# A change to a kernel

A Trainium2 kernel in Tile for eight cores. Each change is traced through the code before it is run; then its result is given, and at the end why.

## The inputs

From the reference program:

~~~python
kernel_name = 'mk_adj_resnorm_d2_adj_r2_90cfc2'
~~~

The reference program's inputs, by name, type and shape, before any split over the cores:

~~~text
x: bfloat16 [4096, 128]
adj: bfloat16 [4096, 4096]
L0_gnn_x2: bfloat16 [4096, 128]
L0_gnn_eps1: bfloat16 [1]
L0_gnn_eps2: bfloat16 [1]
L0_gnn_W1: bfloat16 [3, 128, 128]
L0_gnn_b1: bfloat16 [3, 128]
L0_gnn_W2: bfloat16 [3, 128, 128]
L0_gnn_b2: bfloat16 [3, 128]
L0_gnn_Wm: bfloat16 [128, 256]
L0_gnn_bm: bfloat16 [128]
L1_gnn_gcn_w: bfloat16 [128, 128]
L1_gnn_gcn_b: bfloat16 [128]
L1_gnn_ln_g: bfloat16 [128]
L1_gnn_ln_b: bfloat16 [128]
L1_gnn_w_in: bfloat16 [128, 512]
L1_gnn_conv_w: bfloat16 [256, 4]
L1_gnn_conv_b: bfloat16 [256]
L1_gnn_w_xp: bfloat16 [256, 40]
L1_gnn_w_dt: bfloat16 [8, 256]
L1_gnn_b_dt: bfloat16 [256]
L1_gnn_A_log: bfloat16 [256, 16]
L1_gnn_D_skip: bfloat16 [256]
L1_gnn_w_out: bfloat16 [256, 128]
~~~

## The kernel

This version passes the check below.

~~~python
from contextlib import ExitStack
import concourse.bass as bass
from concourse import mybir
from concourse.libnrt import ArmIdentity
from concourse.masks import make_identity
from concourse.replica_groups import get_dma_mask_from_physical
BF = mybir.dt.bfloat16
F32 = mybir.dt.float32
AF = mybir.ActivationFunctionType
ALU = mybir.AluOpType
GROUP = [list(range(8))]
N = 4096
KB = 32
NS = 2
W = 259
OD, EV = 2, 131
EPS = 1e-5
ARMS = {}
for _k in range(512):
    _a = ArmIdentity(_k, n=512)
    ARMS[(_a.node_id_4, _a.logical)] = _a.pa
def to_first(arm):
    rank = arm.logical % 8
    cores = [ARMS[(arm.node_id_4, arm.logical - rank + r)] for r in range(8)]
    return rank, cores[0], [get_dma_mask_from_physical(c.phys, cores[0].phys) for c in cores]
def input_shard_spec():
    return {}
def kernel(tc, ins, outs):
    nc = tc.nc
    out = outs[0]
    pid_s = nc.sync.partition_id()
    pid_v = nc.vector.partition_id()
    ET = mybir.EngineType
    with (
        tc.tile_pool(name="cst", bufs=1) as cst,
        tc.tile_pool(name="big", bufs=1) as big,
        tc.tile_pool(name="wk", bufs=2) as wk,
        tc.tile_pool(name="ps", bufs=1, space=bass.MemoryType.PSUM) as ps,
        ExitStack() as late,
        tc.manual_schedule(engines={ET.PE, ET.Activation, ET.DVE, ET.Pool, ET.SP}),
    ):
        early = ExitStack()
        st1 = early.enter_context(tc.tile_pool(name="st1", bufs=1))
        ps1 = early.enter_context(tc.tile_pool(name="ps1", bufs=1, space=bass.MemoryType.PSUM))
        def mm(o, l, r, st=True, sp=True):
            nc.tensor.matmul(o, l, r, start=st, stop=sp)
        nc.scalar.preload_act_table_set("natural_log_exp_and_others")
        adj = ins["adj"]
        adj_v = adj[:, :].rearrange("(b p two) k -> b two p k", p=128, two=2)
        adj_n = [st1.tile([128, N], BF, name="adjn", bufs=4) for _ in range(2 * NS)]
        def load_adj(i, pieces, which=None):
            w = N // pieces
            for c in which or range(pieces):
                nc.sync.dma_start(
                    out=adj_n[i][:, c * w:(c + 1) * w],
                    in_=adj_v[bass.ds(pid_s + (i // 2) * 8, 1), i % 2, :, c * w:(c + 1) * w].rearrange("u p k -> (u p) k"),
                )
        xk = st1.tile([128, 16, 2, 128], BF, name="xk")
        x2k = st1.tile([128, 16, 2, 128], BF, name="x2k")
        halo = st1.tile([6, N], BF, name="halo")
        def load_x(t, name):
            v = ins[name][:, :].rearrange("(b p two) f -> p b two f", p=128, two=2)
            for c in range(4):
                nc.sync.dma_start(out=t[:, 4 * c:4 * c + 4], in_=v[:, 4 * c:4 * c + 4])
        load_adj(0, 4)
        wrap = nc.sync.snap((pid_s * 256 + (N - 3)) % N)
        nc.sync.dma_start(out=halo[0:3, :], in_=adj[bass.ds(wrap, 3), :])
        nc.sync.dma_start(out=halo[3:6, :], in_=adj[bass.ds(pid_s * 256 + 2045, 3), :])
        load_x(xk, "x")
        load_adj(1, 4)
        load_x(x2k, "L0_gnn_x2")
        load_adj(2, 4, (0, 1))
        w_nat = cst.tile([128, 8, 128], BF, name="w_nat")
        for t, name in enumerate(("L0_gnn_W1", "L0_gnn_W2")):
            nc.sync.dma_start(out=w_nat[:, 3 * t:3 * t + 3, :], in_=ins[name][:, :, :].rearrange("l o f -> o l f"))
        nc.sync.dma_start(out=w_nat[:, 6:8, :], in_=ins["L0_gnn_Wm"][:, :].rearrange("o (t f) -> o t f", t=2))
        load_adj(2, 4, (2, 3))
        load_adj(3, 2)
        ident = cst.tile([128, 128], BF, name="ident")
        make_identity(nc, ident[:])
        gd = nc.gpsimd.dma_start
        bcol_b = cst.tile([128, 9], BF, name="bcol_b")
        for t, name in enumerate(("L0_gnn_eps1", "L0_gnn_eps2")):
            gd(out=bcol_b[:, 6 + t:7 + t], in_=ins[name][:].rearrange("(u o) -> u o", u=1).to_broadcast([128, 1]))
        for t, name in enumerate(("L0_gnn_b1", "L0_gnn_b2")):
            gd(out=bcol_b[:, 3 * t:3 * t + 3], in_=ins[name][:, :].rearrange("l o -> o l"))
        bm_b = cst.tile([128, 128], BF, name="bm_b")
        gd(out=bm_b[:], in_=ins["L0_gnn_bm"][:].rearrange("(u o) -> u o", u=1).to_broadcast([128, 128]))
        gd(out=bcol_b[:, 8:9], in_=ins["L1_gnn_gcn_b"][:].rearrange("(p o) -> p o", o=1))
        OFF_CB, OFF_DT = 0, 256
        brow = cst.tile([128, 512], BF, name="brow")
        nc.vector.memset(brow[:], 0.0)
        junk0 = ps.tile([128, 512], F32, name="junk0", tag="c", bufs=2)
        for _ in range(8):
            mm(junk0[:], brow[:, 0:128], brow[:])
        w_xp = cst.tile([128, 2, 40], BF, name="w_xp")
        gd(out=w_xp[:], in_=ins["L1_gnn_w_xp"][:, :].rearrange("(a p) k -> p a k", p=128))
        w_in = cst.tile([128, 512], BF, name="w_in")
        gd(out=w_in[:], in_=ins["L1_gnn_w_in"][:, :])
        cw_b = cst.tile([128, 2, 4], BF, name="cw_b")
        w_dt = cst.tile([8, 256], BF, name="w_dt")
        alog_b = cst.tile([128, 4], BF, name="alog_b")
        gcn_w = cst.tile([128, 128], BF, name="gcn_w")
        lng_b = cst.tile([128, 2], BF, name="lng_b")
        dsk_b = cst.tile([128, 2], BF, name="dsk_b")
        w_out = cst.tile([128, 2, 128], BF, name="w_out")
        nc.sync.dma_start(out=cw_b[:], in_=ins["L1_gnn_conv_w"][:, :].rearrange("(a p) k -> p a k", p=128))
        nc.sync.dma_start(out=w_dt[:], in_=ins["L1_gnn_w_dt"][:, :])
        alog_v = ins["L1_gnn_A_log"][:, :].rearrange("(a c h d) n -> c (d n) a h", a=2, c=8, h=2)
        for a in range(2):
            nc.sync.dma_start(out=alog_b[:, 2 * a:2 * a + 2], in_=alog_v[bass.ds(pid_s, 1), :, a, :].rearrange("u p h -> (u p) h"))
        for o, name in ((OFF_CB, "L1_gnn_conv_b"), (OFF_DT, "L1_gnn_b_dt")):
            nc.sync.dma_start(out=brow[0:1, o:o + 256], in_=ins[name][:].rearrange("(u o) -> u o", u=1))
        nc.sync.dma_start(out=gcn_w[:], in_=ins["L1_gnn_gcn_w"][:, :])
        for t, name in enumerate(("L1_gnn_ln_g", "L1_gnn_ln_b")):
            nc.sync.dma_start(out=lng_b[:, t:t + 1], in_=ins[name][:].rearrange("(p o) -> p o", o=1))
        nc.sync.dma_start(out=dsk_b[:], in_=ins["L1_gnn_D_skip"][:].rearrange("(a p) -> p a", p=128))
        nc.sync.dma_start(out=w_out[:], in_=ins["L1_gnn_w_out"][:, :].rearrange("(a p) o -> p a o", p=128))
        ones = cst.tile([128, 256], BF, name="ones")
        nc.vector.memset(ones[:], 1.0)
        mean_m = cst.tile([128, 128], BF, name="mean_m")
        nc.vector.memset(mean_m[:], 1.0 / 128)
        eighth = cst.tile([128, 128], BF, name="eighth")
        nc.vector.memset(eighth[:], 0.125)
        epsc = cst.tile([128, 1], F32, name="epsc")
        nc.vector.memset(epsc[:], EPS)
        c40 = cst.tile([128, 1], F32, name="c40")
        nc.vector.memset(c40[:], 40.0)
        hmask = cst.tile([128, 8], F32, name="hmask")
        nc.vector.memset(hmask[:], 1.0)
        nc.vector.memset(hmask[:, 0:1], 0.0)
        SW = 4 + NS * 1024
        states = [cst.tile([128, SW], BF, name=f"state{q}") for q in range(4)]
        for q in range(4):
            nc.gpsimd.memset(states[q][:], 0.0)
        CW, BW = 516, 4098
        cb = cst.tile([128, 6 * CW + NS * BW], BF, name="cb")
        BO = [2 * CW, 4 * CW + BW]
        SL = [0, CW, 2 * CW + BW, 3 * CW + BW, 4 * CW + 2 * BW, 5 * CW + 2 * BW]
        CO = [[SL[i] for i in o] for o in ((1, 0, 2, 3), (4, 5, 3, 2))]
        bs = [cb[:, o:o + 2048].rearrange("p (r e m) -> p r e m", r=8, e=2) for o in BO]
        cs = [cb[:, o + 2048:o + 4096].rearrange("p (e r m) -> p e r m", e=2, r=8) for o in BO]
        for o in SL:
            nc.vector.memset(cb[:, o:o + 1], 0.0)
            nc.vector.memset(cb[:, o + 513:o + 514], 0.0)
        for j in range(NS):
            nc.vector.memset(cb[:, BO[j] + 4096:BO[j] + BW], 0.0)
        xs_dt = [cst.tile([128, 8, 128], BF, name=f"xsdt{j}") for j in range(NS)]
        for t in xs_dt:
            nc.vector.memset(t[64:128].rearrange("p r m -> p (r m)"), 0.0)
        xs_du = [cst.tile([32, 8, 256], BF, name=f"xsdu{j}") for j in range(NS)]
        hm = cst.tile([128, 1], F32, name="hm")
        cen_m = cst.tile([128, 128], BF, name="cen_m")
        w_t = cst.tile([128, 8, 128], BF, name="w_t")
        bcol = cst.tile([128, 9], F32, name="bcol")
        xb = cst.tile([128, NS, 2, 128], BF, name="xb")
        def setup_l0():
            nc.vector.tensor_copy(hm[:], hmask[:, bass.ds(pid_v, 1)])
            nc.vector.tensor_tensor(cen_m[:], ident[:], mean_m[:], ALU.subtract)
            pt = ps.tile([128, 8, 128], BF, name="pt", tag="c", bufs=2)
            for i in range(8):
                nc.tensor.transpose(pt[:, i, :], w_nat[:, i, :], ident[:])
            nc.scalar.copy(w_t[:], pt[:])
        def setup_cols():
            nc.vector.tensor_copy(bcol[:], bcol_b[:])
            nc.vector.tensor_scalar(bcol[:, 6:8], bcol[:, 6:8], 2.0, None, ALU.add)
        def setup_res():
            for j in range(NS):
                nc.vector.tensor_tensor(
                    xb[:, j], xk[:, bass.ds(pid_v + 8 * j, 1)].rearrange("p u two f -> p (u two) f"),
                    bm_b[:].unsqueeze(1).to_broadcast([128, 2, 128]), ALU.add)
        e0 = cst.tile([128, 4, 128], BF, name="e0")
        e1 = cst.tile([128, 4, 128], BF, name="e1")
        es = cst.tile([128, 4, 128], BF, name="es")
        sel8 = cst.tile([8, 128], BF, name="sel8")
        rsel = cst.tile([128, 2, 4, 128], BF, name="rsel")
        a_sc = cst.tile([128, 4], F32, name="a_sc")
        mrow = cst.tile([128, W], BF, name="mrow")
        nc.vector.memset(mrow[:], 0.0)
        lnb_m = cst.tile([128, W], BF, name="lnb_m")
        lng = cst.tile([128, 2], F32, name="lng")
        dsk = cst.tile([128, 2], F32, name="dsk")
        cw = cst.tile([128, 2, 4], F32, name="cw")
        diag = cst.tile([128, 4, 2, 128], BF, name="diag")
        w_k = cst.tile([128, 4, 2, 128], BF, name="w_k")
        xdt_t = cst.tile([8, 2, 128], BF, name="xdt_t")
        w_c = cst.tile([128, 2, 256], BF, name="w_c")
        w_bc = cst.tile([128, 2, 2, 128], BF, name="w_bc")
        def setup_bc():
            for t in range(2):
                for a in range(2):
                    nc.gpsimd.tensor_copy(
                        w_bc[:, a, t, :].rearrange("p (d n) -> p d n", n=16),
                        w_xp[:, a, 8 + 16 * t:24 + 16 * t].unsqueeze(1).to_broadcast([128, 8, 16]),
                    )
        def setup_sel():
            for t, e in ((0, e0), (1, e1)):
                nc.gpsimd.tensor_copy(
                    e[:].rearrange("p (a h) (d n) -> p a (h d) n", a=2, n=16),
                    ident[:, 0:64].rearrange("p (a e c) -> p e a c", a=2, e=2)[:, t].unsqueeze(3).to_broadcast([128, 2, 16, 16]),
                )
            nc.gpsimd.tensor_add(es[:], e0[:], e1[:])
            nc.gpsimd.tensor_copy(
                sel8[:].rearrange("p (d n) -> p d n", n=16), ident[0:8, 0:8].unsqueeze(2).to_broadcast([8, 8, 16]))
        def setup_diag():
            nc.gpsimd.tensor_copy(cw[:], cw_b[:])
            for k in range(4):
                for a in range(2):
                    nc.gpsimd.tensor_scalar(diag[:, k, a, :], ident[:], cw[:, a, k:k + 1], 0.0, ALU.mult, ALU.add)
        def setup_wk(k):
            pk = ps.tile([128, 2, 128], F32, name="pk", tag="c", bufs=2)
            for a in range(2):
                mm(pk[:, a, :], ones[:, 0:128], diag[:, k, a, :])
            nc.vector.tensor_tensor(w_k[:, k, :, :], pk[:], w_in[:, 0:256].rearrange("p (a c) -> p a c", a=2), ALU.mult)
        def setup_wc1():
            pt = ps.tile([8, 2, 128], BF, name="pt8", tag="c", bufs=2)
            for a in range(2):
                nc.tensor.transpose(pt[:, a, :], w_xp[:, a, 0:8], ident[:])
            nc.vector.tensor_copy(xdt_t[:], pt[:])
        def setup_wc2():
            pk = ps.tile([128, 2, 256], F32, name="pk2", tag="c", bufs=2)
            for a in range(2):
                mm(pk[:, a, :], xdt_t[:, a, :], w_dt[:])
            nc.vector.tensor_copy(w_c[:], pk[:])
        def setup_rsel(t):
            pt = ps.tile([128, 4, 128], BF, name="pt", tag="c", bufs=2)
            for q in range(4):
                nc.tensor.transpose(pt[:, q, :], (e0, e1)[t][:, q, :], ident[:])
            nc.vector.tensor_copy(rsel[:, t, :, :], pt[:])
        w_outc = cst.tile([128, 2, 128], BF, name="w_outc")
        def setup_out():
            for a in range(2):
                st = wk.tile([128, 6], F32, name="st")
                nc.vector.bn_stats(st[:], w_out[:, a, :])
                mv = wk.tile([128, 1, 2], F32, name="mv")
                nc.vector.bn_aggr(mv[:, 0, :], st[:])
                nc.vector.tensor_scalar(w_outc[:, a, :], w_out[:, a, :], mv[:, 0, 0:1], None, ALU.subtract)
        def setup_a():
            nc.scalar.activation(a_sc[:], alog_b[:], AF.Exp)
            nc.vector.tensor_scalar(a_sc[:], a_sc[:], -1.0, None, ALU.mult)
            nc.vector.tensor_copy(lng[:], lng_b[:])
            nc.vector.tensor_copy(dsk[:], dsk_b[:])
            for c0, c1 in ((0, OD), (EV - 1, EV)):
                nc.vector.tensor_scalar(mrow[0:1, c0:c1], hm[0:1, :].to_broadcast([1, c1 - c0]), 1e30, -1e30, ALU.mult, ALU.add)
            nc.vector.tensor_copy(lnb_m[:], lng_b[:, 1:2].to_broadcast([128, W]))
            nc.vector.tensor_scalar(lnb_m[:, 0:OD], lnb_m[:, 0:OD], hm[:], None, ALU.mult)
            nc.vector.tensor_scalar(lnb_m[:, EV - 1:EV], lnb_m[:, EV - 1:EV], hm[:], None, ALU.mult)
        adj_t = big.tile([128, KB, NS * W], BF, name="adj_t")
        x_new = cst.tile([128, NS, 2, 128], BF, name="x_new")
        x_all = big.tile([128, 16, 2, 128], BF, name="x_all")
        g_ps = [ps.tile([128, W], F32, name=f"g{j}", tag=f"g{j}") for j in range(NS)]
        axs = [ps1.tile([128, 2, 128], F32, name="ax", tag="ax", bufs=2) for i in range(4)]
        def layer_norm(srcs, dsts, on_act=0):
            n = len(srcs)
            mv = wk.tile([128, n, 2], F32, name="mv")
            for i, src in enumerate(srcs):
                st = wk.tile([128, 6], F32, name="st")
                nc.vector.bn_stats(st[:], src)
                nc.vector.bn_aggr(mv[:, i, :], st[:])
            yield
            lv = wk.tile([128, n, 1], F32, name="lv")
            nc.scalar.activation(lv[:], mv[:, :, 1:2], AF.Ln, bias=epsc[:])
            nc.scalar.activation(lv[:], lv[:], AF.Exp, scale=-0.5)
            yield
            for i in range(n - on_act, n):
                nb = wk.tile([128, 1], F32, name="nb")
                nc.vector.scalar_tensor_tensor(nb[:], mv[:, i, 0:1], -1.0, lv[:, i, :], ALU.mult, ALU.mult)
                nc.scalar.activation(dsts[i], srcs[i], AF.Identity, bias=nb[:], scale=lv[:, i, :])
            for i in range(n - on_act):
                nc.vector.tensor_scalar(dsts[i], srcs[i], mv[:, i, 0:1], lv[:, i, :], ALU.subtract, ALU.mult)
        def l1_products(i, j, r0=0, r1=8):
            for r in range(r0, r1):
                b, two = (i // 2) * 8 + r, i % 2
                mm(g_ps[j][:], x_all[:, b, two, :], adj_t[:, 2 * b + two, j * W:(j + 1) * W], i == 0 and r == 0, i == 3 and r == 7)
        def tcol(i):
            return (i // 2) * W + (EV, OD)[i % 2]
        def tr(i, b):
            pt = ps.tile([128, 8, 128], BF, name="pt", tag="t", bufs=2)
            for k in range(8):
                kb = b * 8 + k
                src = adj_n[i][:, (kb // 2) * 256:(kb // 2 + 1) * 256].rearrange("p (m two) -> p two m", two=2)[:, kb % 2, :]
                nc.tensor.transpose(pt[:, k, :], src, ident[:])
            dst = adj_t[:, b * 8:(b + 1) * 8, tcol(i):tcol(i) + 128]
            if b % 2 and i < 2:
                nc.scalar.copy(dst, pt[:])
            else:
                nc.vector.tensor_copy(dst, pt[:])
        def prod(i, g):
            t = g // 4
            for kb in range((g % 4) * 8, (g % 4) * 8 + 8):
                mm(axs[i][:, t, :], (xk, x2k)[t][:, kb // 2, kb % 2, :], adj_t[:, kb, tcol(i):tcol(i) + 128], kb == 0, kb == KB - 1)
        def l0_chain(i):
            j, two = i // 2, i % 2
            h2 = wk.tile([128, 2, 128], BF, name="h2")
            nc.vector.tensor_tensor(h2[:], axs[i][:], bcol[:, 6:8].unsqueeze(2).to_broadcast([128, 2, 128]), ALU.mult)
            hs = [h2[:, 0, :], h2[:, 1, :]]
            yield
            for l in range(3):
                for t in range(2):
                    pl = ps.tile([128, 128], F32, name="pl", tag="t" if i == 3 else "c", bufs=2)
                    mm(pl[:], w_t[:, 3 * t + l, :], hs[t])
                    h = wk.tile([128, 128], BF, name=f"h{t}", bufs=3)
                    if t == 0 or i < 3:
                        nc.scalar.activation(h[:], pl[:], AF.Relu, bias=bcol[:, 3 * t + l:3 * t + l + 1])
                    else:
                        nc.vector.tensor_scalar(h[:], pl[:], bcol[:, 3 * t + l:3 * t + l + 1], 0.0, ALU.add, ALU.max)
                    hs[t] = h[:]
                yield
            pl = ps.tile([128, 128], F32, name="pl", tag="t" if i == 3 else "c", bufs=2)
            mm(pl[:], ident[:], xb[:, j, two, :], True, False)
            for t in range(2):
                mm(pl[:], hs[t], w_t[:, 6 + t, :], False, t == 1)
            yield from layer_norm([pl[:]], [x_new[:, j, two, :]])
            dst = x_all[:, j * 8:(j + 1) * 8, two, :]
            with tc.collective(replica_groups=GROUP, shared_outs=[dst], sems=1) as cc:
                (sem,) = cc.sems
                inc = cc.remote_dma_broadcast_einops(dst, x_new[:, j, two, :], remote_sem=sem, repeat="R p f -> S p R f")
                cc.wait_inc(sem, inc, acquire=[dst])
            yield
        def halo_tr(pt, k0, k1):
            for kb in range(k0, k1):
                src = halo[:, (kb // 2) * 256:(kb // 2 + 1) * 256].rearrange("p (m two) -> p two m", two=2)[:, kb % 2, :]
                nc.tensor.transpose(pt[:, kb, :], src, ident[0:6, 0:6])
        def halo_cols(pt):
            for j in range(NS):
                nc.vector.tensor_copy(adj_t[:, :, j * W:j * W + 1], pt[:, :, 3 * j:3 * j + 1])
                nc.vector.tensor_copy(adj_t[:, :, j * W + 1:j * W + 2], pt[:, :, 3 * j + 2:3 * j + 3])
                nc.vector.tensor_copy(adj_t[:, :, j * W + EV - 1:j * W + EV], pt[:, :, 3 * j + 1:3 * j + 2])
        setup_sel()
        setup_bc()
        setup_diag()
        for b in range(4):
            tr(0, b)
        pth = ps.tile([128, KB, 6], BF, name="pth", tag="c", bufs=2)
        for g in range(4):
            halo_tr(pth, 8 * g, 8 * g + 8)
            prod(0, g)
        tr(1, 0)
        halo_cols(pth)
        tr(1, 1)
        prod(1, 0)
        tr(1, 2)
        prod(1, 1)
        tr(1, 3)
        prod(1, 2)
        prod(0, 4)
        prod(1, 3)
        for g in range(5, 8):
            prod(0, g)
        setup_cols()
        c0, c1, c2, c3 = (l0_chain(i) for i in range(4))
        next(c0)
        tr(2, 0)
        prod(1, 4)
        tr(2, 1)
        prod(1, 5)
        setup_l0()
        prod(1, 6)
        tr(2, 2)
        prod(1, 7)
        next(c0)
        next(c1)
        tr(2, 3)
        setup_res()
        prod(2, 0)
        next(c0)
        prod(2, 1)
        tr(3, 0)
        next(c0)
        prod(2, 2)
        tr(3, 1)
        next(c0)
        prod(2, 3)
        prod(2, 4)
        next(c0)
        prod(2, 5)
        next(c0)
        next(c1)
        tr(3, 2)
        prod(2, 6)
        next(c1)
        tr(3, 3)
        prod(2, 7)
        next(c2)
        next(c1)
        prod(3, 0)
        next(c1)
        prod(3, 1)
        next(c1)
        prod(3, 2)
        prod(3, 3)
        next(c1)
        next(c2)
        prod(3, 4)
        next(c2)
        prod(3, 5)
        next(c2)
        prod(3, 6)
        next(c2)
        prod(3, 7)
        next(c2)
        next(c3)
        next(c2)
        l1_products(0, 0, 0, 4)
        next(c3)
        l1_products(0, 0, 4, 8)
        next(c3)
        l1_products(0, 1, 0, 4)
        next(c3)
        l1_products(0, 1, 4, 8)
        next(c3)
        setup_wk(0)
        setup_wk(1)
        l1_products(1, 0, 0, 2)
        next(c3)
        l1_products(1, 0, 2, 8)
        next(c3)
        setup_wk(2)
        setup_wk(3)
        setup_a()
        setup_wc1()
        l1_products(2, 0)
        setup_wc2()
        l1_products(3, 0)
        early.close()
        sc = late.enter_context(tc.tile_pool(name="sc", bufs=2, reuse_waits="tile"))
        ps2 = late.enter_context(tc.tile_pool(name="ps2", bufs=1, space=bass.MemoryType.PSUM, reuse_waits="tile"))
        zg = cst.tile([128, NS, 2, 2, 128], BF, name="zg")
        skip = cst.tile([128, NS, 2, 2, 128], BF, name="skip")
        kept = {}
        def chain(j):
            def pst(shape, name, tag=None):
                return ps.tile(shape, F32, name=name, tag=tag or ("c", "t")[j], bufs=2)
            gt = wk.tile([128, W], BF, name="gt")
            nc.scalar.copy(gt[:], g_ps[j][:])
            yield
            ph = pst([128, W], "ph")
            if j == 0:
                mm(ph[:], ones[:, 0:128], mrow[:], True, False)
            mm(ph[:], gcn_w[:], gt[:], j == 1, True)
            hr = wk.tile([128, W], BF, name="hr")
            if j == 0:
                nc.scalar.activation(hr[:], ph[:], AF.Relu, bias=bcol[:, 8:9])
            else:
                nc.vector.tensor_scalar(hr[:], ph[:], bcol[:, 8:9], 0.0, ALU.add, ALU.max)
            yield
            pc = pst([128, W], "pc")
            mm(pc[:], cen_m[:], hr[:])
            sq = wk.tile([128, W], BF, name="sq")
            if j == 0:
                nc.scalar.activation(sq[:], pc[:], AF.Square)
            else:
                pcs = wk.tile([128, W], BF, name="pcs", bufs=1)
                nc.vector.tensor_copy(pcs[:], pc[:])
                nc.vector.tensor_tensor(sq[:], pcs[:], pcs[:], ALU.mult)
                pc = pcs
            yield
            pv = pst([128, W], "pv")
            mm(pv[:], mean_m[:], sq[:])
            rs = wk.tile([128, W], F32, name="rsw")
            nc.scalar.activation(rs[:], pv[:], AF.Ln, bias=epsc[:])
            nc.scalar.activation(rs[:], rs[:], AF.Exp, scale=-0.5)
            yield
            hn = wk.tile([128, W], BF, name="hn")
            nc.vector.tensor_tensor(hn[:], pc[:], rs[:], ALU.mult)
            h = wk.tile([128, W], BF, name="hln")
            if j == 0:
                nc.vector.scalar_tensor_tensor(h[:], hn[:], lng[:, 0:1], lnb_m[:], ALU.mult, ALU.add)
            else:
                nc.vector.tensor_scalar(h[:], hn[:], lng[:, 0:1], lng[:, 1:2], ALU.mult, ALU.add)
            yield
            taps = ((OD - 2, EV - 1, OD - 1, EV), (EV - 1, OD - 1, EV, OD))
            ev = wk.tile([128, 2, 256], F32, name="ev")
            u = wk.tile([128, 2, 2, 128], BF, name="u")
            uf = u[:].rearrange("p a e m -> p a (e m)")
            pxs = []
            for a in range(2):
                px = pst([128, 2, 128], "px")
                pxf = px[:].rearrange("p e m -> p (e m)")
                mm(pxf, brow[:, OFF_CB + a * 128:OFF_CB + (a + 1) * 128], ones[:, 0:256], True, False)
                for e in range(2):
                    for k in range(4):
                        mm(px[:, e, :], w_k[:, k, a, :], h[:, taps[e][k]:taps[e][k] + 128], False, e == 1 and k == 3)
                if j == 0:
                    nc.vector.tensor_scalar(ev[:, a, :], pxf, -40.0, None, ALU.max)
                pxs.append(pxf)
            yield
            for a in range(2):
                if j == 0:
                    nc.scalar.activation(ev[:, a, :], ev[:, a, :], AF.Exp, scale=-1.0)
                else:
                    nc.scalar.activation(ev[:, a, :], pxs[a], AF.Relu, bias=c40[:])
                    nc.scalar.activation(ev[:, a, :], ev[:, a, :], AF.Exp, scale=-1.0, bias=c40[:])
            for a in range(2):
                nc.scalar.activation(ev[:, a, :], ev[:, a, :], AF.Ln, bias=1.0)
            for a in range(2):
                nc.scalar.activation(ev[:, a, :], ev[:, a, :], AF.Exp, scale=-1.0)
            if j:
                yield
            for a in range(2):
                nc.vector.tensor_tensor(uf[:, a, :], pxs[a], ev[:, a, :], ALU.mult)
                if j or a:
                    yield
            pd = pst([128, 2, 256], "pd", "c")
            for o in range(2):
                mm(pd[:, o, :], brow[:, OFF_DT + o * 128:OFF_DT + (o + 1) * 128], ones[:, 0:256], True, False)
                for a in range(2):
                    mm(pd[:, o, :], w_c[:, a, o * 128:(o + 1) * 128], uf[:, a, :], False, a == 1)
            if j == 1:
                yield
            pbc = pst([128, 2, 256], "pbc", "c")
            for t in range(2):
                for a in range(2):
                    mm(pbc[:, t, :], w_bc[:, a, t, :], uf[:, a, :], a == 0, a == 1)
            bcb = wk.tile([128, 4, 128], BF, name="bcb")
            if j == 0:
                nc.vector.tensor_copy(bcb[:], pbc[:].rearrange("p t (e m) -> p (t e) m", e=2))
            else:
                nc.scalar.copy(bcb[:], pbc[:].rearrange("p t (e m) -> p (t e) m", e=2))
            yield
            av = wk.tile([128, 2, 256], F32, name="av")
            nc.scalar.activation(av[:], pd[:], AF.Abs)
            nc.scalar.activation(av[:], av[:], AF.Exp, scale=-1.0)
            if j:
                yield
            nc.scalar.activation(av[:], av[:], AF.Ln, bias=1.0)
            yield
            sdt = wk.tile([128, 2, 2, 128], BF, name="sdt")
            nc.vector.scalar_tensor_tensor(sdt[:].rearrange("p a e m -> p a (e m)"), pd[:], 0.0, av[:], ALU.max, ALU.add)
            yield
            sdu = wk.tile([128, 2, 2, 128], BF, name="sdu")
            nc.vector.tensor_tensor(sdu[:], sdt[:], u[:], ALU.mult)
            kept[j] = (h, u, bcb, sdu, sdt)
            yield
        def exchange(j):
            dt_d, du_d = xs_dt[j][0:64, :, :], xs_du[j][:]
            b_d, c_d = bs[j], cs[j]
            with tc.collective(replica_groups=GROUP, shared_outs=[dt_d, du_d, b_d, c_d], sems=4) as cc:
                s0, s1, s2, s3 = cc.sems
                yield
                h, u, bcb, sdu, sdt = kept[j]
                def send_b():
                    return cc.remote_dma_broadcast_einops(b_d, bcb[:, 0:2, :], remote_sem=s2, repeat="R p g m -> S p R g m")
                def send_t():
                    return cc.remote_dma_broadcast_einops(
                        dt_d, sdt[:].rearrange("p a e m -> p (a e) m"), remote_sem=s0,
                        rearrange="R (S c) g m -> S (g c) R m", sizes=dict(S=8))
                def send_u():
                    return cc.remote_dma_broadcast_einops(
                        du_d, sdu[:].rearrange("p a e m -> p a (e m)"), remote_sem=s1,
                        rearrange="R (S c) a f -> S (a c) R f", sizes=dict(S=8))
                if j == 0:
                    inc_b, inc_t, inc_u = send_b(), send_t(), send_u()
                else:
                    inc_u, inc_t, inc_b = send_u(), send_t(), send_b()
                inc_c = cc.remote_dma_broadcast_einops(c_d, bcb[:, 2:4, :], remote_sem=s3, repeat="R p g m -> S p g R m")
                cc.wait_inc(s0, inc_t, acquire=[dt_d])
                cc.wait_inc(s1, inc_u, acquire=[du_d])
                cc.wait_inc(s2, inc_b, acquire=[b_d])
                cc.wait_inc(s3, inc_c, acquire=[c_d])
            yield
        skz = cst.tile([128, 2, 2, 128], BF, name="skz")
        gates = {}
        def gate_cb(j):
            pr = wk.tile([128, 128], BF, name="pr", bufs=1)
            bcb = kept[j][2]
            nc.gpsimd.tensor_tensor(pr[:], bcb[:, 0, :], bcb[:, 2, :], ALU.mult)
            yield
            pcb = ps.tile([128, 128], F32, name="pcb", tag="c", bufs=2)
            mm(pcb[:], eighth[:], pr[:])
            cbs = wk.tile([128, 128], F32, name=f"cbs{j}", bufs=1)
            if j:
                nc.scalar.copy(cbs[:], pcb[:])
            else:
                nc.vector.tensor_copy(cbs[:], pcb[:])
            gates["cb", j] = cbs
        def gate_tcb(j):
            tcb = wk.tile([128, 2, 128], BF, name="tcb", bufs=1)
            nc.gpsimd.tensor_tensor(
                tcb[:], kept[j][3][:, :, 0, :], gates["cb", j][:].unsqueeze(1).to_broadcast([128, 2, 128]), ALU.mult)
            gates["tcb", j] = tcb
        def gate_z(j):
            h, u, bcb, sdu, sdt = kept[j]
            pz = ps.tile([128, 2, 2, 128], F32, name="pz", tag="c", bufs=2)
            for a in range(2):
                for e in range(2):
                    mm(pz[:, a, e, :], w_in[:, 256 + a * 128:384 + a * 128], h[:, (EV, OD)[e]:(EV, OD)[e] + 128])
            pzf = pz[:].rearrange("p a e m -> p a (e m)")
            nc.scalar.copy(zg[:, j].rearrange("p a e m -> p a (e m)"), pzf)
            yield
            ez = wk.tile([128, 2, 256], F32, name="ez", tag="av")
            nc.scalar.activation(ez[:], pzf, AF.Relu, bias=c40[:])
            yield
            nc.scalar.activation(ez[:], ez[:], AF.Exp, scale=-1.0, bias=c40[:])
            yield
            nc.scalar.activation(ez[:], ez[:], AF.Ln, bias=1.0)
            yield
            sg = wk.tile([128, 2, 256], BF, name=f"sg{j}", bufs=1)
            nc.scalar.activation(sg[:], ez[:], AF.Exp, scale=-1.0)
            gates[j] = sg
            yield
        def gate_u(j):
            u = kept[j][1]
            for a in range(2):
                if j:
                    nc.scalar.mul(skip[:, j, a], u[:, a], dsk[:, a:a + 1])
                else:
                    nc.vector.tensor_scalar(skip[:, j, a], u[:, a], dsk[:, a:a + 1], None, ALU.mult)
        def gate_skip(j):
            (nc.vector if j else nc.gpsimd).tensor_tensor(
                skip[:, j, :, 0, :], skip[:, j, :, 0, :], gates["tcb", j][:], ALU.add)
        def gate_mul(eng, z, sg):
            eng.tensor_tensor(z, z, sg, ALU.mult)
        def by_row(j):
            return gates[j][:].rearrange("p a (e m) -> p a e m", e=2)
        def gate_skz():
            for e in range(2):
                nc.vector.tensor_tensor(skz[:, :, e, :], skip[:, 1, :, e, :], zg[:, 1, :, e, :], ALU.mult)
        steps = [(j, hf, q) for j in range(NS) for hf in range(2) for q in range(4)]
        NST = len(steps)
        live = {}
        def s_dma(s, n):
            j, hf, q = steps[s]
            r0 = 4 * hf
            ur = sc.tile([128, 2, 1024], BF, name="ur", bufs=2)
            for k in range(n):
                nc.sync.dma_start(
                    out=ur[:, k],
                    in_=xs_du[j][8 * (q + k):8 * (q + k) + 8, r0:r0 + 4, :].rearrange("p r f -> p (r f)").unsqueeze(1).to_broadcast([8, 16, 1024]))
                live[s + k] = dict(ur=ur)
        def s_exp(s):
            j, hf, q = steps[s]
            d = live[s]
            xf = xs_dt[j][:, 4 * hf:4 * hf + 4, :].rearrange("p r m -> p (r m)")
            if s == 0:
                s_sel(0)
            pa = ps2.tile([128, 2, 512], F32, name="pa")
            mm(pa[:, 0, :], e0[:, q, :], xf)
            mm(pa[:, 1, :], e1[:, q, :], xf)
            if s == 0:
                s_sel(1)
            psm = ps.tile([128, 512], F32, name="psm", tag="g0")
            mm(psm[:], es[:, q, :], xf)
            d["a01"] = sc.tile([128, 2, 512], BF, name="a01", bufs=3)
            nc.scalar.activation(d["a01"][:], pa[:], AF.Exp, scale=a_sc[:, q:q + 1])
            d["ap"] = sc.tile([128, 512], F32, name="ap", bufs=3)
            nc.scalar.activation(d["ap"][:], psm[:], AF.Exp, scale=a_sc[:, q:q + 1])
        def s_bb0():
            bbs = sc.tile([128, 2, 4, 2, 128], BF, name="bb", bufs=2)
            live[0]["bb"] = bbs[:, 0]
            for e in range(2):
                nc.vector.tensor_tensor(bbs[:, 0, :, e, :], live[0]["sel", e], bs[0][:, 0:4, e, :], ALU.mult)
                yield
        def s_bb(s, n=1):
            j, hf, q = steps[s]
            bbs = sc.tile([128, 2, 4, 2, 128], BF, name="bb", bufs=2)
            for k in range(n):
                live[s + k]["bb"] = bbs[:, k]
            b = bs[j][:, 4 * hf:4 * hf + 4]
            nc.vector.tensor_tensor(
                bbs[:, 0:n].rearrange("p k r e m -> p k (r e m)"), live[s]["ur"][:, 0:n],
                b.rearrange("p r e m -> p (r e m)").unsqueeze(1).to_broadcast([128, n, 1024]), ALU.mult)
        def s_sel(e):
            o = ps.tile([128, 4, 128], F32, name="sel", tag="c", bufs=2)
            mm(o[:], sel8[:], xs_du[0][0:8, 0:4, e * 128:(e + 1) * 128])
            live[0]["sel", e] = o[:]
        def s_w(s):
            j, hf, q = steps[s]
            d = live[s]
            d["w"] = sc.tile([128, 512], BF, name="w", bufs=3)
            (nc.vector if s == 0 else nc.gpsimd).tensor_tensor(
                d["w"][:].rearrange("p (r m) -> p r m", r=4), d["bb"][:, :, 0, :],
                d["a01"][:, 1, :].rearrange("p (r m) -> p r m", r=4), ALU.mult)
        def s_cas(s):
            j, hf, q = steps[s]
            d = live[s]
            nc.gpsimd.tensor_tensor(
                cb[:, CO[j][q] + 1:CO[j][q] + 513], cs[j][:, 0, 4 * hf:4 * hf + 4, :].rearrange("p r m -> p (r m)"), d["a01"][:, 0, :], ALU.mult)
        def s_beta(s):
            d = live[s]
            d["pb"] = ps.tile([128, 512], F32, name="pb", tag="t", bufs=2)
            mm(d["pb"][:].rearrange("p (r m) -> p r m", r=4), ident[:], d["bb"][:, :, 1, :], True, False)
            mm(d["pb"][:], ident[:], d["w"][:], False, True)
        def s_scan(s):
            j, hf, q = steps[s]
            d = live[s]
            st = states[q]
            o = (2 * j + hf) * 512
            init = 0.0 if o == 0 else st[:, o + 1:o + 2]
            nc.vector.tensor_tensor_scan(st[:, o + 2:o + 514], d["ap"][:], d["pb"][:], init, ALU.mult, ALU.add)
        def s_y(s):
            j, hf, q = steps[s]
            d = live[s]
            st = states[q]
            o = (2 * j + hf) * 512
            d["y"] = sc.tile([128, 2, 514], BF, name="y")
            c_lo, c_hi = CO[j][q], BO[j] + 3072 + 512 * hf
            if s == NST - 2:
                nc.gpsimd.tensor_tensor(d["y"][:, 1, 0:256], cb[:, c_hi:c_hi + 256], st[:, o + 2:o + 258], ALU.mult)
                nc.vector.tensor_tensor(d["y"][:, 0, 0:514], cb[:, c_lo:c_lo + 514], st[:, o:o + 514], ALU.mult)
                nc.vector.tensor_tensor(d["y"][:, 1, 256:512], cb[:, c_hi + 256:c_hi + 512], st[:, o + 258:o + 514], ALU.mult)
                return
            for m0, m1 in ((0, 514),) if s < NST - 1 else ((0, 258), (258, 514)):
                ca = cb[:, c_lo + m0:c_lo + m1]
                sa = st[:, o + m0:o + m1]
                c = bass.AP(ca.tensor, ca.offset, [list(ca.ap[0]), [c_hi - c_lo, 2], [1, m1 - m0]])
                sv = bass.AP(sa.tensor, sa.offset, [list(sa.ap[0]), [2, 2], [1, m1 - m0]])
                nc.vector.tensor_tensor(d["y"][:, :, m0:m1], c, sv, ALU.mult)
        ys = {}
        def s_out(s, half=None):
            j, hf, q = steps[s]
            d = live[s]
            split = s >= NST - 4
            for h in range(2 if split else 1):
                if half not in (None, h):
                    continue
                if q == 0:
                    live["yp", h] = ps.tile([128, 512], F32, name="yp", tag=f"g{1 - h}")
                yp = live["yp", h]
                y = d["y"]
                m0, m1 = (256 * h, 256 * h + 256) if split else (0, 512)
                if s == NST - 2:
                    if h == 0:
                        for e, g in ((0, 0), (0, 1), (1, 1), (1, 0)):
                            mm(live["yp", g][:, 0:256], rsel[:, e, q, :], y[:, e, 256 * g + 1 - e:256 * g + 257 - e], False, False)
                    continue
                mm(yp[:, 0:m1 - m0], rsel[:, 1, q, :], y[:, 1, m0:m1], q == 0, False)
                mm(yp[:, 0:m1 - m0], rsel[:, 0, q, :], y[:, 0, m0 + 1:m1 + 1], False, q == 3)
                if q == 3:
                    if hf == 0:
                        ys[j] = sc.tile([64, 8, 128], BF, name="ys")
                    yd = ys[j][:, 4 * hf + m0 // 128:4 * hf + m1 // 128, :].rearrange("p r m -> p (r m)")
                    nc.scalar.copy(yd, yp[0:64, 0:m1 - m0])
        yrs, pos = {}, {}
        fas = [sc.tile([128, 8, 256], BF, name=f"fa{j}", bufs=1) for j in range(NS)]
        odd = sc.tile([128, NS, 128], BF, name="odd", bufs=1)
        def y_bcast(j, cc, sem):
            yr = yrs[j]
            inc = cc.remote_dma_broadcast_einops(
                yr[:], ys[j][:], remote_sem=sem, rearrange="R (g c) S m -> S (R c) g m", sizes=dict(g=4))
            cc.wait_inc(sem, inc, acquire=[yr[:]])
        def send_y(j):
            yrs[j] = sc.tile([128, 4, 128], BF, name="yr")
            with tc.collective(replica_groups=GROUP, shared_outs=[yrs[j][:]], sems=1) as cc:
                yield
                y_bcast(j, cc, cc.sems[0])
            yield
        def finale():
            yrs[1] = sc.tile([128, 4, 128], BF, name="yr")
            outs_ = [yrs[1][:]] + [t[:, 1:8, 0:128] for t in fas] + [t[:, :, 128:256] for t in fas]
            with tc.collective(replica_groups=GROUP, shared_outs=outs_, sems=2 * NS + 3) as cc:
                yield
                y_bcast(1, cc, cc.sems[2 * NS + 2])
                out_early(0)
                out_y(0)
                gate_skip(1)
                gate_mul(nc.vector, zg[:, 1, :, 1, :], by_row(1)[:, :, 1, :])
                gate_skz()
                out_early(1)
                out_y(1)
                out_norm(0)
                out_send(0, cc)
                out_store(0, cc)
                out_norm(1)
                out_send(1, cc)
                out_store(1, cc)
                out_done(cc)
                cc.wait_inc(
                    cc.sems[2 * NS + 1], NS * nc.gpsimd.remote_dma_broadcast_local_sem_inc,
                    acquire_for_writing=[odd[:]], block_collective=True)
            yield
        def out_early(j):
            pos[j] = [ps.tile([128, 128], F32, name=f"po{e}", tag="tc"[j], bufs=2)[:] for e in range(2)]
            for e in range(2):
                out_part(j, e)
        def out_part(j, e):
            mm(pos[j][e], ident[:], x_new[:, j, e, :], True, False)
            for a in range(2 if j else 0):
                mm(pos[j][e], skz[:, a, e, :], w_outc[:, a, :], False, False)
        def out_y(j):
            ygs = [sc.tile([128, 2, 128], BF, name=f"yg{e}") for e in range(2)]
            yr = yrs[j][:].rearrange("p (a e) m -> p a e m", e=2)
            if j == 0:
                for e in range(2):
                    nc.vector.tensor_tensor(ygs[e][:], yr[:, :, e, :], skip[:, j, :, e, :], ALU.add)
            for e in range(2):
                nc.vector.tensor_tensor(ygs[e][:], ygs[e][:] if j == 0 else yr[:, :, e, :], zg[:, j, :, e, :], ALU.mult)
            if j == 0:
                nc.vector.tensor_tensor(ygs[1][:], ygs[1][:], by_row(0)[:, :, 1, :], ALU.mult)
            for e in range(2):
                for a in range(2):
                    mm(pos[j][e], ygs[e][:, a, :], w_outc[:, a, :], False, a == 1)
        def out_norm(j):
            dsts = [fas[j][:, 0, 0:128], odd[:, j, :]]
            var = wk.tile([128, 2], F32, name="var")
            for e in range(2):
                nc.scalar.activation(dsts[e], pos[j][e], AF.Square, scale=128.0 ** -0.5, accum_out=var[:, e:e + 1])
            rstd = wk.tile([128, 2], F32, name="rstd")
            nc.scalar.activation(rstd[:], var[:], AF.Ln, bias=epsc[:])
            nc.scalar.activation(rstd[:], rstd[:], AF.Exp, scale=-0.5)
            nc.scalar.mul(dsts[0], pos[j][0], rstd[:, 0:1])
            nc.vector.tensor_scalar(dsts[1], pos[j][1], rstd[:, 1:2], None, ALU.mult)
        def out_send(j, cc):
            fa, sem = fas[j], cc.sems[j]
            for arm in tc.SwitchCoreId([ET.Pool]):
                rank, first, masks = to_first(arm)
                if rank:
                    cc.remote_dma(
                        fa[:, rank, 0:128], fa[:, 0, 0:128], remote_sem=sem,
                        pid=first.pnc, routing_id=first.rid, dma_engine_mask=masks[rank], local_sem=cc.sems[NS])
            inc = cc.remote_dma_broadcast_einops(
                fa[:, :, 128:256], odd[:, j, :], remote_sem=cc.sems[NS + 1 + j], repeat="R p f -> S p R f",
                local_sem=cc.sems[2 * NS + 1])
            cc.wait_inc(cc.sems[NS + 1 + j], inc, acquire=[fa[:, :, 128:256]])
        def out_store(j, cc):
            fa, sem = fas[j], cc.sems[j]
            for arm in tc.SwitchCoreId([ET.Pool, ET.SP]):
                rank, first, masks = to_first(arm)
                if rank == 0:
                    cc.wait_inc(sem, sum(m.bit_count() for m in masks[1:]), acquire=[fa[:, 1:8, 0:128]])
                    nc.sync.dma_start(
                        out=out[j * 2048:(j + 1) * 2048, :].rearrange("(r p two) f -> p r (two f)", p=128, two=2), in_=fa[:])
        def out_done(cc):
            for arm in tc.SwitchCoreId([ET.Pool]):
                rank, first, masks = to_first(arm)
                if rank:
                    cc.wait_inc(
                        cc.sems[NS], NS * masks[rank].bit_count(),
                        acquire_for_writing=[t[:, 0, 0:128] for t in fas], block_collective=True)
        c0, c1 = chain(0), chain(1)
        junk = ps2.tile([128, 2, 512], F32, name="junk", tag="pa")
        junks = [junk[:, 0, :]]
        def warm(n=1):
            for _ in range(n):
                mm(junks[-1], ident[:], adj_t[:, 0, 0:512])
        setup_out()
        next(c0)
        l1_products(1, 1, 0, 2)
        next(c0)
        l1_products(1, 1, 2, 7)
        next(c0)
        l1_products(1, 1, 7, 8)
        l1_products(2, 1, 0, 3)
        next(c0)
        l1_products(2, 1, 3, 8)
        l1_products(3, 1)
        next(c1)
        next(c0)
        next(c0)
        next(c1)
        warm(1)
        next(c1)
        warm(1)
        next(c0)
        next(c1)
        warm(3)
        next(c1)
        next(c0)
        next(c0)
        next(c1)
        next(c0)
        next(c0)
        x0 = exchange(0)
        next(x0)
        next(x0)
        next(x0, None)
        cb0 = gate_cb(0)
        next(cb0)
        warm(1)
        setup_rsel(0)
        setup_rsel(1)
        warm(2)
        next(cb0, None)
        gate_u(0)
        gate_tcb(0)
        gate_skip(0)
        next(c1)
        def bg_gen():
            yield from gate_z(0)
            next(cb1, None)
            yield from gate_z(1)
        bg = bg_gen()
        cb1 = gate_cb(1)
        junks.append(ps.tile([128, 512], F32, name="junk2", tag="g1")[:])
        s_dma(1, 1)
        s_dma(2, 2)
        live[0] = {}
        s_exp(0)
        bb0 = s_bb0()
        next(bb0)
        next(c1)
        warm(2)
        next(bb0)
        s_exp(1)
        s_w(0)
        s_cas(0)
        s_beta(0)
        next(c1)
        s_bb(1)
        next(c1)
        LAST = NST - 1
        for s in range(LAST):
            if s % 2 == 0 and s + 4 < NST:
                s_dma(s + 4, 2)
            if s + 2 < NST:
                s_exp(s + 2)
            if 3 <= s <= 7 or (s > 8 and s % 4):
                next(bg, None)
            if s and s % 2 == 0:
                if s < LAST - 1:
                    s_out(s - 2)
                s_out(s - 1)
            if s == LAST - 3:
                s_bb(s + 2, 2)
            s_scan(s)
            if s % 2 == 0 and s + 2 < LAST - 1:
                s_bb(s + 2, 2)
            if s == 2:
                next(c1)
                next(c1)
            if s == LAST - 1:
                s_cas(LAST)
                s_scan(LAST)
                s_y(s)
            elif s % 2:
                s_y(s - 1)
                s_y(s)
            if s < LAST - 2:
                s_w(s + 1)
                s_cas(s + 1)
                s_beta(s + 1)
            elif s == LAST - 2:
                s_w(s + 1)
                s_beta(s + 1)
                s_w(LAST)
                s_cas(s + 1)
                junks.append(ps2.tile([128, 2, 512], F32, name="junk3", tag="pa")[:, 0, :])
                s_out(s - 1)
                s_beta(LAST)
            else:
                for _ in bg:
                    pass
                gate_u(1)
                gate_tcb(1)
                gate_mul(nc.gpsimd, zg[:, 1, :, 0, :], by_row(1)[:, :, 0, :])
                warm(5)
                s_out(s)
                s_y(LAST)
                s_out(LAST)
            if s == 0:
                next(c1)
            if s < 2:
                next(c1)
            if s == 0:
                x1 = exchange(1)
                next(x1)
            if s == 2:
                next(x1)
                next(x1, None)
            if s == 6:
                next(cb1)
            if s in (7, 12):
                open_y = finale() if s > 8 else send_y(0)
                next(open_y)
            if s == 8:
                gate_mul(nc.gpsimd, zg[:, 0, :, 0, :], by_row(0)[:, :, 0, :])
            if s == 9:
                next(open_y)
                next(open_y, None)
        next(open_y)
        next(open_y, None)
~~~

## The check

Each version is built for the chip and then run in the instruction-level simulator with its race detector on. The run must end, and the outputs must be finite and agree with the reference within bounds. A version can fail by a data race, a semaphore race, a deadlock, NaN or inf, wrong values, a read of memory that it has not written, or a refusal by the build. The simulator fills memory that was never written with NaN and refuses most reads of bytes that still belong to an earlier tile. Tile gives a tile its slot at its first write; tiles of one tag take their slots in the order in which the code first writes them, while other ready work may be reordered; a deadlock over slots is found when the kernel is built.

## Change 1, to the kernel above

~~~diff
--- before.py
+++ after.py
@@ -628,7 +628,7 @@
                     out=ur[:, k],
                     in_=xs_du[j][8 * (q + k):8 * (q + k) + 8, r0:r0 + 4, :].rearrange("p r f -> p (r f)").unsqueeze(1).to_broadcast([8, 16, 1024]))
                 live[s + k] = dict(ur=ur)
-        def s_exp(s):
+        def s_exp(s, between=None):
             j, hf, q = steps[s]
             d = live[s]
             xf = xs_dt[j][:, 4 * hf:4 * hf + 4, :].rearrange("p r m -> p (r m)")
@@ -637,8 +637,8 @@
             pa = ps2.tile([128, 2, 512], F32, name="pa")
             mm(pa[:, 0, :], e0[:, q, :], xf)
             mm(pa[:, 1, :], e1[:, q, :], xf)
-            if s == 0:
-                s_sel(1)
+            if between:
+                between()
             psm = ps.tile([128, 512], F32, name="psm", tag="g0")
             mm(psm[:], es[:, q, :], xf)
             d["a01"] = sc.tile([128, 2, 512], BF, name="a01", bufs=3)
@@ -661,7 +661,7 @@
                 bbs[:, 0:n].rearrange("p k r e m -> p k (r e m)"), live[s]["ur"][:, 0:n],
                 b.rearrange("p r e m -> p (r e m)").unsqueeze(1).to_broadcast([128, n, 1024]), ALU.mult)
         def s_sel(e):
-            o = ps.tile([128, 4, 128], F32, name="sel", tag="c", bufs=2)
+            o = ps.tile([128, 4, 128], F32, name="sel", tag=("g1", "c")[e], bufs=1 + e)
             mm(o[:], sel8[:], xs_du[0][0:8, 0:4, e * 128:(e + 1) * 128])
             live[0]["sel", e] = o[:]
         def s_w(s):
@@ -881,20 +881,19 @@
             yield from gate_z(1)
         bg = bg_gen()
         cb1 = gate_cb(1)
-        junks.append(ps.tile([128, 512], F32, name="junk2", tag="g1")[:])
         s_dma(1, 1)
         s_dma(2, 2)
         live[0] = {}
-        s_exp(0)
+        s_exp(0, lambda: s_sel(1))
         bb0 = s_bb0()
         next(bb0)
         next(c1)
+        next(bb0)
+        junks.append(ps.tile([128, 512], F32, name="junk2", tag="g1")[:])
         warm(2)
-        next(bb0)
-        s_exp(1)
         s_w(0)
         s_cas(0)
-        s_beta(0)
+        s_exp(1, lambda: s_beta(0))
         next(c1)
         s_bb(1)
         next(c1)
~~~

### Trace

1. The hunks in order.
 - `s_exp` gains `between=None`.
 - `if s == 0: s_sel(1)` becomes `if between: between()`, between the two `pa` matmuls and the `psm` matmul.
 - `s_sel(e)` moves e=0 to PSUM tag `g1` with `bufs=1`; e=1 stays in `c` with `bufs=2`.
 - The `junk2` tile() call (tag `g1`) moves down past both `next(bb0)`.
 - `s_exp(0)` is passed `lambda: s_sel(1)`.
 - The second `next(bb0)` goes ahead of `warm(2)`.
 - `s_w(0)` and `s_cas(0)` go ahead of `s_exp(1)`, and `s_beta(0)` runs inside `s_exp(1)`.

2. Python side. `s_exp(0, lambda: s_sel(1))` still opens with `if s == 0: s_sel(0)`, so `live[0]["sel", 0]` and `live[0]["sel", 1]` are both set before `bb0 = s_bb0()`. `live[0] = {}` comes earlier. In the loop `s_exp(s + 2)` passes nothing, so `between` is None and no `s_sel` follows; the old condition gave none there either. `live[1]` exists from `s_dma(1, 1)`. Names hold.

3. Tags and banks. `("g1", "c")[e], bufs=1 + e` gives (g1, 1) and (c, 2). Pool `ps` has `bufs=1`, so `g_ps[1]`, `junk2` and `yp` all use one g1 slot; every `c` tile says 2. A [128, 4, 128] F32 tile is 2048 bytes, one bank. Total: c 2, t 2, g0 1, g1 1, `pa` 2, making 8. Unchanged and full.

4. Does `sel` e=0 land on a live `g_ps[1]`? Writers of `g_ps[1]` are `l1_products(i, 1)`, ending with `l1_products(3, 1)`; the next line is `next(c1)`, whose first stage does `nc.scalar.copy(gt[:], g_ps[j][:])`, the only reader. Six more `next(c1)` follow before `s_exp(0)`. The slot wait is on that ScalarE copy, queued well before. g1 is free.

5. g1 first writes are now `g_ps[1]`, `sel0`, `junk2`, `yp`. `junk2` is first written in `warm(2)`. Is `sel0` still needed then? Its only reader is the first trip of `s_bb0`, `tensor_tensor(bbs[:, 0, :, 0, :], live[0]["sel", 0], ...)`, emitted at the first `next(bb0)`, two lines before the `warm(2)`. Tile makes the matmul wait for that VectorE read, which also keeps the bank from a PE/DVE collision. After this, `junk2` is not touched: the remaining `warm(5)` uses `junks[-1]`, which is `junk3` by then. `yp` h=0 at s=2 (`s_out(0)`) follows with nothing of `junk2` open.

6. Does moving the append make some `warm` use the old `junk` of tag `pa`? Between the old place and the new one the code calls `s_dma`, `s_exp(0)`, `next(bb0)` and `next(c1)`, none of which calls `warm`. The last write of `junk` is the `warm(2)` after `setup_rsel(1)`, before `pa` of s=0. The old tile is not used after its slot passes on.

7. Tag c with one tile fewer. Around the change: `pt` rsel0 in slot A, `pt` rsel1 in B, `pcb` of `gate_cb(0)` in A, `sel1` in B, `pd` of chain 1 in A, `pbc` in B. `pcb` is read by `tensor_copy(cbs...)` before; `sel1` is read at the second `next(bb0)`. `pd` is written at the tenth `next(c1)` (after `s_bb(1)`), `pbc` at the eleventh (s=0). `pd` is held until the `sdt` step (the fourteenth, s=2). `pz` starts at s=3, after that. No first write waits for a later reader.

8. Tag t. `pb` of s=0 follows chain 1's `px` a=0 and a=1, which hold both slots. Count `next(c1)`: six before `x0`, the seventh after `gate_skip(0)`, the eighth after the first `next(bb0)`. Stage eight is the multiply of `pxs[0]` and stage nine that of `pxs[1]`. `s_beta(0)` now runs inside `s_exp(1)`, after stage eight and before nine. So `pb` takes the slot of `px` a=0, whose last reader is emitted already; `px` a=1 keeps its own slot. No wait points forwards.

9. Cycle test by queue.
 - PE: sel0, pa(0) ×2, sel1, psm(0), warm ×2 (after bb0 e=0), pa(1) ×2 (after ScalarE's exp of pa(0)), the two `pb` matmuls (after w(0) and bb0), psm(1) (after ScalarE's exp of psm(0)).
 - DVE: bb0 e=0, `uf` a=0, bb0 e=1, w(0), `uf` a=1, bb(1).
 - ACT: chain 1's stage seven, a01(0), ap(0), a01(1), ap(1).
 DVE's w(0) needs a01(0), which needs only pa(0), ahead of everything that waits for w(0). `ap(1)` needs psm(1), which waits for w(0); w(0) needs nothing after a01(0) on ACT. No loop. Pool's `s_cas(0)` needs a01(0) and the acquired `cs[0]` only.

10. Are `s_beta(0)`'s operands written first? `live[0]["bb"]` halves e=0 and e=1 come from the two `next(bb0)`; `d["w"]` from `s_w(0)` on VectorE, now two lines before. `d["a01"]` of s=0 is from `s_exp(0)`. The `a01`, `ap` and `bb` tiles keep their first-write order; `w` has its own slot.

11. Accumulation. The `pb` pair, start then no start, stays back to back in one bank; `pa` and `psm` are in other banks. The Trainium skill's PSUM page says a first matmul clears bits only in its own 2 KiB bank, so placing the pair between pa(1) and psm(1) harms neither. Each `sel` is a single start matmul, complete in itself.

12. Legality. `s_bb0` has one PSUM input (`sel`) and one SBUF input (`bs[0]`), within the PSUM page's limit of one for VectorE. Collectives do not move: both remaining steps of `x0` precede this code, `x1` opens at s=0, so `xs_du[0]` and `bs[0]` are acquired as before.

13. Weighing. The riskiest new access is `sel0` in the g1 bank between `g_ps[1]` and `junk2`; the ScalarE copy in chain 1's first stage closes the front, and the first `next(bb0)` ahead of `warm(2)` closes the back. The moved `s_beta(0)` finds its slot and operands ready. The forecast is a pass.

Verdict before the run: it passes the check (chance of passing: 93 in 100).

### Result

The version passed the check.

## Why change 1 passed

A near version deadlocked:

~~~text
concourse.bass_interp.DeadlockException: Deadlock detected!
Tile ur_1269 (needed by I-1270, InstDMACopy from kernel.py::627) is waiting for a slot of tag 'ur' (without tag= or offset=, a tile's tag is its name) of pool 'sc' (bufs=2); all of that tag's slots are held by ur_1220, ur_1222.
Tile sel_1225 (needed by I-1226, InstMatmult from kernel.py::46) is waiting for a slot of tag 't' of pool 'ps' (bufs=2); all of that tag's slots are held by px_1151, px_1161.
If the tiles on a line above must be live at the same time, raise bufs= for their tag or give some of them another tag.
[cut]
~~~

From that version to this one:

~~~diff
--- before.py
+++ after.py
@@ -662,5 +662,5 @@
                 b.rearrange("p r e m -> p (r e m)").unsqueeze(1).to_broadcast([128, n, 1024]), ALU.mult)
         def s_sel(e):
-            o = ps.tile([128, 4, 128], F32, name="sel", tag="t", bufs=2)
+            o = ps.tile([128, 4, 128], F32, name="sel", tag=("g1", "c")[e], bufs=1 + e)
             mm(o[:], sel8[:], xs_du[0][0:8, 0:4, e * 128:(e + 1) * 128])
             live[0]["sel", e] = o[:]
@@ -882,5 +882,4 @@
         bg = bg_gen()
         cb1 = gate_cb(1)
-        junks.append(ps.tile([128, 512], F32, name="junk2", tag="g1")[:])
         s_dma(1, 1)
         s_dma(2, 2)
@@ -890,6 +889,7 @@
         next(bb0)
         next(c1)
+        next(bb0)
+        junks.append(ps.tile([128, 512], F32, name="junk2", tag="g1")[:])
         warm(2)
-        next(bb0)
         s_w(0)
         s_cas(0)
~~~

The place most likely to break is the slot that the first `sel` matmul waits for.

In the near version both `sel` tiles used tag `t`. Chain 1's two `px` tiles hold both of its slots, as the message says: "all of that tag's slots are held by px_1151, px_1161". `sel_1225` is likely the first `sel`.

A `px` slot is freed by the multiply into `uf[:, a, :]`. For a=0 that comes at the eighth `next(c1)`. Its VectorE position is behind the first `next(bb0)`, which reads that same `sel`. So the matmul waited for a VectorE instruction queued behind one that needs the matmul. The `ur_1269` line is likely a consequence: `s_bb(1)`, a reader of a held `ur`, is later in that stalled queue.

Now `tag=("g1", "c")[e]` gives e=0 a slot whose previous tile, `g_ps[1]`, has its last read in chain 1's first stage, and e=1 a slot of `c`. Neither waits for a VectorE read that is queued behind `bb0`. The first `next(bb0)` reads the g1 tile before `warm(2)` writes `junk2` there.

The deciding rule comes from the setup and the message: a tile takes its slot at its first write, and waits while all of that tag's slots are held, in the near version by the two `px` tiles until their last readers are done. The first passing kernel kept both `sel` tiles in `c`.

The trace in hindsight. The forecast was right. Steps 4, 5 and 7 decided it: the fronts and backs of the g1 and c slots. Step 8 saw that `px` a=0 and a=1 hold both slots of `t`, which is what the near version ran into.

Step 5 is false in "two lines before the `warm(2)`": the first `next(bb0)` stands four lines before it, followed by `next(c1)`, the second `next(bb0)` and the `junk2` append. The order claimed holds. The other counts recheck: eight banks, stage eight for `px` a=0, stage fourteen for `sdt`.

The pass settles the slot order and the moved `s_beta(0)` in the build and the simulator. A run on the chip: not run.

To carry over. When a PSUM tile moves to another tag, find the last reader of each tile that holds that tag's slots. Check that this reader is not queued, on an in-order engine, behind a reader of the moved tile.
